# A change to a kernel

A Trainium2 kernel in raw Bass. Each change is traced through the code before it is run; then its result is given, and at the end why.

## The inputs

From the reference program:

~~~python
kernel_name = 'mk_xattn_ffn_d1_seqx_r8_2118c0'
~~~

The reference program's inputs, by name, type and shape:

~~~text
x: float32 [32, 64, 256]
ctx_512: float32 [32, 64, 64]
L0_ffn_router_w: float32 [64, 256]
L0_ffn_gate_up_proj: float32 [64, 128, 256]
L0_ffn_down_proj: float32 [64, 256, 64]
L0_ffn_shared_gate_w: float32 [64, 256]
L0_ffn_shared_up_w: float32 [64, 256]
L0_ffn_shared_down_w: float32 [256, 64]
L0_ffn_shared_expert_gate_w: float32 [1, 256]
~~~

## The kernel

This version passes the check below. Parts that the changes do not touch are left out, as marked.

~~~python
from contextlib import ExitStack
import concourse.bass as bass
from concourse import mybir
F32 = mybir.dt.float32
F32R = mybir.dt.float32r
BF16 = mybir.dt.bfloat16
I32 = mybir.dt.int32
U32 = mybir.dt.uint32
ALU = mybir.AluOpType
ACT = mybir.ActivationFunctionType
AX = mybir.AxisListType.X
P = 128
# ... lines 13 to 15 left out
T = B * S // P
# ... lines 17 to 50 left out
def live(s, lag, rounds):
    return not isinstance(s, int) or 0 <= s - lag < rounds
# ... lines 53 to 86 left out
            before=sb("before", [P, P], BF16),
# ... lines 88 to 103 left out
    before, ones, iota_e, list_base, dest = k["before"], k["ones"], k["iota_e"], k["list_base"], k["dest"]
# ... lines 105 to 249 left out
def route(nc, k, lists, ctx_):
    acc, w_fs, w_sd, mean, rstd, ident = k["acc"], k["w_fs"], k["w_sd"], k["mean"], k["rstd"], k["ident"]
    kvmask, pick, before, ones = k["kvmask"], k["pick"], k["before"], k["ones"]
    iota_e, list_base, dest, weights, chosen = k["iota_e"], k["list_base"], k["dest"], k["weights"], k["chosen"]
    esum = k["esum"]
    with ExitStack() as ctx:
# ... lines 256 to 261 left out
        UR, KV_DMAS = 4, 3
# ... lines 263 to 350 left out
        pe_l = Steps(sem("pe_l"), "logits")
        act_l = Steps(sem("act_l"), "logits")
# ... lines 353 to 360 left out
        pe_sh = Steps(sem("pe_sh"), "shared")
        dve_sh = Steps(sem("dve_sh"), "shared")
# ... lines 363 to 387 left out
        def _(act):
# ... lines 389 to 391 left out
            def load(s, u):
                if later(s, 1):
                    act.wait_ge(*pe_q.past(s - 1, "t"))
                x_t = acc[:, at(s), :].rearrange("p o (v g d) -> p g (o v) d", g=G, d=D)
                for c in range(2):
                    ins = nc.scalar.activation(q_tok[:, :, c, :].rearrange("p g (v d) -> p g v d", d=D), x_t,
                                               ACT.Identity, bias=shift[:, at(s)], scale=rstd[:, at(s)])
                ins.then_inc(*act_load.up("tokens"))
            def key_copy(s, u):
                act.wait_ge(*pe_key.past(s, "t"))
                if later(s, 2):
                    act.wait_ge(*dve_keys.past(s - 2, "spread"))
                nc.scalar.copy(key_t[u % 2][:, :], ps_key).then_inc(*act_key.up("copy"))
            def q_high(s, u):
                act.wait_ge(*pe_q.past(s, "t"))
                if later(s, 2):
                    act.wait_ge(*pe_t.past(s - 2, "t1"))
                    act.wait_ge(*pe_s.past(s - 2, "s3"))
                nc.scalar.copy(q_hi[u % 2][:, :, :, :], ps_qb).then_inc(*act_q.up("high"))
            def values(s, u):
                act.wait_ge(kv_loaded[u], (s - u) * (KV_DMAS * 16 // UR) + KV_DMAS * 16)
                if later(s, 2):
                    act.wait_ge(*pe_v.past(s - 2, "v1"))
                for c in range(2):
                    rows = slice(c * KS, (c + 1) * KS)
                    src = val_in[u][rows, :, :].rearrange("p b (v c d) -> p b v c d", c=2, d=D)[:, :, :, c, :]
                    ins = nc.scalar.copy(vals[u % 2][rows, :, c:KV:2, 0:D], src)
                ins.then_inc(*act_v.up("vals"))
            def exps(s, b):
                act.wait_ge(*pe_t.past(s, f"t{b}"))
                if later(s, 1):
                    act.wait_ge(*pe_v.past(s - 1, f"v{b}"))
                for h in range(2):
                    nc.scalar.activation(probs[b][:, 2 * h:2 * h + 2, :], ps_t[:, 2 * h:2 * h + 2, :],
                                         ACT.Exp, scale=SCALE).then_inc(*act_t.up(f"t{b}{'ab'[h]}"))
            def exps0(s, u):
                exps(s, 0)
            def exps1(s, u):
                exps(s, 1)
            def norm(s, u):
                act.wait_ge(*dve_mv.past(s, "mean"))
                nc.scalar.activation(ln_v[:, :], mv[:, 1:2], ACT.Ln, bias=eps[:, 0:1]).then_inc(*act_n.up("ln"))
                act.wait_ge(*act_n.past(s, "ln"))
                if later(s, 1):
                    act.wait_ge(*dve_n.past(s - 1, "shift"))
                nc.scalar.activation(rs2[:, :], ln_v[:, :], ACT.Exp, scale=-0.5).then_inc(*act_n.up("rstd"))
            def norm_row(s, u):
                act.wait_ge(*dve_n.past(s, "shift"))
                if later(s, UR):
                    act.wait_ge(scattered[u], (s - u) * (16 * TOPK // UR))
                nc.scalar.activation(row[u][:, 0:C], acc[:, at(s), :].rearrange("p o c -> p (o c)"),
                                     ACT.Identity, bias=shift2[:, 0:1], scale=rs_new[:, 0:1]
                                     ).then_inc(*act_row.up("row"))
            def h_copy(s, u):
                act.wait_ge(*pe_h.past(s, "h_t"))
                if later(s, 1):
                    act.wait_ge(*pe_l.past(s - 1, "logits"))
                nc.scalar.copy(h_t[:, :, :], ps_ht).then_inc(*act_h.up("h_t"))
            def logits(s, u):
                act.wait_ge(*pe_l.past(s, "logits"))
                if later(s, 1):
                    act.wait_ge(*dve_g.past(s - 1, "hid"))
                    act.wait_ge(*dve_lmax.past(s - 1, "nlmax"))
                nc.scalar.copy(lg[:, :], ps_lg).then_inc(*act_l.up("logits"))
            def gates(s, u):
                act.wait_ge(*act_l.past(s, "logits"))
                nc.scalar.activation(eg[:, 0:I], lg[:, E:E + I], ACT.Exp, scale=-1.0).then_inc(*act_g.up("e_gates"))
                nc.scalar.activation(eg[:, I:I + 1], lg[:, FS - 1:FS], ACT.Exp, scale=-1.0
                                     ).then_inc(*act_g.up("e_weight"))
                act.wait_ge(*act_g.past(s, "e_weight"))
                nc.scalar.activation(den[:, :], eg[:, :], ACT.Ln, bias=1.0).then_inc(*act_g.up("ln"))
                act.wait_ge(*act_g.past(s, "ln"))
                if later(s, 2):
                    act.wait_ge(*dve_sh.past(s - 2, "shared"))
                nc.scalar.activation(sig[u % 2][:, :], den[:, :], ACT.Exp, scale=-1.0).then_inc(*act_g.up("sig"))
            def choices(s, u):
                act.wait_ge(*dve_lmax.past(s, "nlmax"))
                if later(s, 1):
                    act.wait_ge(*dve_r.past(s - 1, "index"))
                nc.scalar.activation(ex[:, :], lg[:, 0:E], ACT.Exp, bias=nlmax[:, 0:1],
                                     accum_out=esum[:, at(s)]).then_inc(*act_e.up("exp"))
            def hid_copy(s, u):
                act.wait_ge(*pe_hid.past(s, "hid"))
                if later(s, 1):
                    act.wait_ge(*pe_sh.past(s - 1, "shared"))
                nc.scalar.copy(hid_t[:, :], ps_hid).then_inc(*act_hid.up("hid"))
            def step(s, u):
                if live(s, 1, T):
# ... lines 480 to 497 stand in the diff
                if live(s, 0, T):
                    load(s, u)
                if live(s, 1, T):
                    values(s - 1, (u - 1) % UR)
            pipelined(act, step, T, LAG, UR, 8)
        @block.tensor
        def _(pe):
            def key_t_(s, u):
                if later(s, 5):
                    pe.wait_ge(*act_hid.past(s - 5, "hid"))
                elif later(s, 1):
                    pe.wait_ge(*act_key.past(s - 1, "copy"))
                pe.wait_ge(*dve_load.past(s, "low"))
                pe.transpose(ps_key, key_hl[:, :, :].bitcast(F32), ident[:, :]).then_inc(*pe_key.up("t"))
            def q_t(s, u):
                if later(s, 1):
                    pe.wait_ge(*dve_q.past(s - 1, "low"))
                pe.wait_ge(*act_load.past(s, "tokens"))
                for g in range(G):
                    mm = pe.transpose(ps_q[:, g, :], q_tok[:, g, :, :], ident[:, :])
                mm.then_inc(*pe_q.up("t"))
            def scores(s, u, i):
                if i == 0:
                    pe.wait_ge(*dve_q.past(s, "low"))
                    pe.wait_ge(*dve_keys.past(s, "spread"))
                b, g2 = i // 2, i % 2
                if i >= 2:
                    pe.wait_ge(*dve_s.past(s, f"s{i - 2}"))
                elif later(s, 1):
                    pe.wait_ge(*dve_s.past(s - 1, f"s{i + 2}"))
                for part, q in ((0, q_hi[u % 2]), (1, q_lo[u % 2])):
                    mm = pe.matmul(ps_s[i % 2][:, :, :], q[:, b, 2 * g2:2 * g2 + 2, :],
                                   keys[u % 2][:, b, :, :], start=part == 0, stop=part == 1)
                mm.then_inc(*pe_s.up(f"s{i}"))
            def scores0(s, u):
                scores(s, u, 0)
            def scores1(s, u):
                scores(s, u, 1)
            def scores2(s, u):
                scores(s, u, 2)
            def scores3(s, u):
                scores(s, u, 3)
            def maxima_t(s, u):
                pe.wait_ge(*dve_s.past(s, "copy"))
                if later(s, 1):
                    pe.wait_ge(*dve_v.past(s - 1, "attn"))
                hold(pe, passed)
                pe.transpose(ps_max, negmax[:, :, :, :], ident[:, :]).then_inc(*pe_m.up("max"))
            def attend(s, u, b):
                if b == 0:
                    pe.wait_ge(*dve_m.past(s, "low"))
                if b == 1:
                    pe.wait_ge(*act_t.past(s, "t0b"))
                elif later(s, 1):
                    pe.wait_ge(*act_t.past(s - 1, "t1b"))
                for j in range(4):
                    kj = keys[u % 2][:, b, 2 * j:2 * j + 2, :]
                    o = ps_t[:, j, :]
                    pe.matmul(o, kj, q_hi[u % 2][:, b, :, :], start=True, stop=False)
                    pe.matmul(o, kj, q_lo[u % 2][:, b, :, :], start=False, stop=False)
                    for g2 in range(2):
                        c = (2 * b + g2) * KV + 2 * j
                        mm = pe.matmul(o[:, g2 * P:(g2 + 1) * P], pick[:, c:c + 2, :], negmax_t[:, :],
                                       start=False, stop=g2 == 1)
                mm.then_inc(*pe_t.up(f"t{b}"))
            def attend0(s, u):
                attend(s, u, 0)
            def attend1(s, u):
                attend(s, u, 1)
            def weigh(s, u, b):
                if b == 0:
                    pe.wait_ge(*act_v.past(s, "vals"))
                    pe.wait_ge(*dve_m.past(s, "low"))
                pe.wait_ge(*act_t.past(s, f"t{b}b"))
                for g2 in range(2):
                    for j in range(4):
                        mm = pe.matmul(ps_pv[:, 2 * b + g2, 2 * j:2 * j + 2, :],
                                       probs[b][:, j, g2 * P:(g2 + 1) * P], vals[u % 2][:, b, 2 * j:2 * j + 2, :],
                                       start=True, stop=True)
                mm.then_inc(*pe_v.up(f"v{b}"))
            def weigh0(s, u):
                weigh(s, u, 0)
            def weigh1(s, u):
                weigh(s, u, 1)
            def h_t_(s, u):
                pe.wait_ge(*act_row.past(s, "row"))
                if later(s, 1):
                    pe.wait_ge(*act_hid.past(s - 1, "hid"))
                if live(s, -4, T):
                    pe.wait_ge(*act_key.past(s + 4, "copy"))
                for c in range(CH):
                    mm = pe.transpose(ps_ht[:, c, :], row[u][:, c * P:(c + 1) * P], ident[:, :])
                mm.then_inc(*pe_h.up("h_t"))
            def logits(s, u):
                pe.wait_ge(*act_h.past(s, "h_t"))
                if later(s, 1):
                    pe.wait_ge(*dve_p.past(s - 1, "slot"))
                    pe.wait_ge(*dve_sh.past(s - 1, "shared"))
                for c in range(CH):
                    mm = pe.matmul(ps_lg, h_t[:, c, :], w_fs[:, c, :], start=c == 0, stop=c == CH - 1)
                mm.then_inc(*pe_l.up("logits"))
            def hidden_t(s, u):
                pe.wait_ge(*dve_g.past(s, "hid"))
                hold(pe, passed)
                pe.transpose(ps_hid, hid[:, :], ident[:, :]).then_inc(*pe_hid.up("hid"))
            def ranks(s, u):
                pe.wait_ge(*dve_r.past(s, "picked"))
                pe.wait_ge(*act_l.past(s, "logits"))
                pe.matmul(ps_rank, before[:, :], picked[u % 2][:, :], start=True, stop=False)
                pe.matmul(ps_rank, ones[:, :], chosen[:, u % 2, :], start=False, stop=True).then_inc(*pe_r.up("rank"))
            def shared(s, u):
                pe.wait_ge(*act_hid.past(s, "hid"))
                pe.matmul(ps_sh, hid_t[:, :], w_sd[:, :], start=True, stop=True).then_inc(*pe_sh.up("shared"))
# ... lines 611 to 641 stand in the diff
        @block.vector
        def _(dve):
            dve.memset(eps[:, :], EPS).then_inc(shift_made, 1)
            nc.vector.scalar_tensor_tensor(out=shift[:, :], in0=mean[:, :, 0], scalar=-1.0, in1=rstd[:, :],
                                           op0=ALU.mult, op1=ALU.mult).then_inc(shift_made, 1)
            def load(s, u):
                dve.wait_ge(kv_loaded[u], (s - u) * (KV_DMAS * 16 // UR) + KV_DMAS * 16)
                if later(s, 1):
                    dve.wait_ge(*pe_key.past(s - 1, "t"))
                dve.tensor_copy(key_hl[:, 0, :], key_in[u][:, :]).then_inc(*dve_load.up("high"))
                dve.wait_ge(*dve_load.past(s, "high"))
                dve.tensor_tensor(key_hl[:, 1, :], key_in[u][:, :], key_hl[:, 0, :].bitcast(F32),
                                  ALU.subtract).then_inc(*dve_load.up("low"))
            def q_low(s, u):
                if later(s, 2):
                    dve.wait_ge(*pe_t.past(s - 2, "t1"))
                    dve.wait_ge(*pe_s.past(s - 2, "s3"))
                dve.wait_ge(*act_q.past(s, "high"))
                dve.tensor_tensor(q_lo[u % 2][:, :, :, :], ps_qb, q_hi[u % 2][:, :, :, :].bitcast(F32),
                                  ALU.subtract).then_inc(*dve_q.up("low"))
            def spread(s, u):
                if later(s, 2):
                    dve.wait_ge(*pe_t.past(s - 2, "t1"))
                    dve.wait_ge(*pe_s.past(s - 2, "s3"))
                dve.wait_ge(*act_key.past(s, "copy"))
                src = key_t[u % 2][:, :].rearrange("p (b o t) -> p b o t", b=2, o=1).broadcast_to([P, 2, KV, KS])
                msk = kvmask[:, :].rearrange("p (a v o) -> p a v o", a=1, o=1).broadcast_to([P, 2, KV, KS])
                dve.tensor_tensor(keys[u % 2][:, :, :, :], src, msk, ALU.mult).then_inc(*dve_keys.up("spread"))
            def maximum(s, i):
                dve.wait_ge(*pe_s.past(s, f"s{i}"))
                if i == 0 and later(s, 1):
                    dve.wait_ge(*pe_m.past(s - 1, "max"))
                dve.tensor_reduce(negmax[:, 0, i, :], ps_s[i % 2][:, :, :], AX, ALU.max, negate=True
                                  ).then_inc(*dve_s.up(f"s{i}"))
            def maximum0(s, u):
                maximum(s, 0)
            def maximum1(s, u):
                maximum(s, 1)
            def maximum2(s, u):
                maximum(s, 2)
            def maximum3(s, u):
                maximum(s, 3)
            def maxima_copy(s, u):
                dve.wait_ge(*dve_s.past(s, "s3"))
                dve.tensor_copy(negmax[:, 1, :, :], negmax[:, 0, :, :]).then_inc(*dve_s.up("copy"))
            def maxima_split(s, u):
                dve.wait_ge(*pe_m.past(s, "max"))
                if later(s, 1):
                    dve.wait_ge(*pe_t.past(s - 1, "t1"))
                dve.tensor_copy(negmax_t[:, :], ps_max).then_inc(*dve_m.up("high"))
                dve.wait_ge(*dve_m.past(s, "high"))
                dve.tensor_tensor(negmax_t[32:64, :], ps_max[32:64, :], negmax_t[32:64, :].bitcast(F32),
                                  ALU.subtract).then_inc(*dve_m.up("low"))
            def divide(s, u):
                dve.wait_ge(*pe_v.past(s, "v1"))
                dve.reciprocal(rden[:, :, :], ps_pv[:, :, :, D]).then_inc(*dve_v.up("recip"))
                dve.wait_ge(*dve_v.past(s, "recip"))
                for b in range(2):
                    for g in range(2):
                        rows = slice(g * S, (g + 1) * S)
                        o = attn[b * S:(b + 1) * S, :].rearrange("p (v h g d) -> p h v g d", h=2, g=2, d=D)
                        r = rden[rows, 2 * b:2 * b + 2, :].rearrange("p h (v o) -> p h v o", o=1)
                        ins = dve.tensor_tensor(o[:, :, :, g, :], ps_pv[rows, 2 * b:2 * b + 2, :, 0:D],
                                                r.broadcast_to([S, 2, KV, D]), ALU.mult)
                ins.then_inc(*dve_v.up("attn"))
            def residual(s, u):
                x_t = acc[:, at(s), :].rearrange("p o c -> p (o c)")
                dve.wait_ge(*act_load.past(s, "tokens"))
                dve.wait_ge(*dve_v.past(s, "attn"))
                dve.tensor_tensor(x_t, x_t, attn[:, :], ALU.add).then_inc(*dve_x.up("sum"))
            def statistics(s, u):
                dve.wait_ge(*dve_x.past(s, "sum"))
                hold(dve, passed)
                dve.bn_stats(st[:, :], acc[:, at(s), :].rearrange("p o c -> p (o c)")).then_inc(*dve_st.up("stats"))
            def variance(s, u):
                dve.wait_ge(*dve_st.past(s, "stats"))
                if later(s, 1):
                    dve.wait_ge(*dve_n.past(s - 1, "shift"))
                hold(dve, passed)
                dve.bn_aggr(mv[:, :], st[:, :]).then_inc(*dve_mv.up("mean"))
            def norm(s, u):
                dve.wait_ge(*act_n.past(s, "rstd"))
                if later(s, 1):
                    dve.wait_ge(*act_row.past(s - 1, "row"))
                na, nb = newton[:, 0:1], newton[:, 1:2]
                dve.scalar_tensor_tensor(out=na, in0=mv[:, 1:2], scalar=EPS, in1=rs2[:, :],
                                         op0=ALU.add, op1=ALU.mult).then_inc(*dve_n.up("a"))
                dve.wait_ge(*dve_n.past(s, "a"))
                dve.scalar_tensor_tensor(out=nb, in0=na, scalar=-0.5, in1=rs2[:, :],
                                         op0=ALU.mult, op1=ALU.mult).then_inc(*dve_n.up("b"))
                dve.wait_ge(*dve_n.past(s, "b"))
                dve.scalar_tensor_tensor(out=rs_new[:, :], in0=nb, scalar=1.5, in1=rs2[:, :],
                                         op0=ALU.add, op1=ALU.mult).then_inc(*dve_n.up("rstd"))
                dve.wait_ge(*dve_n.past(s, "rstd"))
                dve.scalar_tensor_tensor(out=shift2[:, :], in0=mv[:, 0:1], scalar=-1.0, in1=rs_new[:, :],
                                         op0=ALU.mult, op1=ALU.mult).then_inc(*dve_n.up("shift"))
            def logit_max(s, u):
                dve.wait_ge(*act_l.past(s, "logits"))
                if later(s, 1):
                    dve.wait_ge(*act_e.past(s - 1, "exp"))
                dve.tensor_reduce(nlmax[:, :], lg[:, 0:E], AX, ALU.max, negate=True).then_inc(*dve_lmax.up("nlmax"))
            def hidden(s, u):
                dve.wait_ge(*act_g.past(s, "sig"))
                dve.tensor_tensor(silu[:, :], lg[:, E:E + I], sig[u % 2][:, 0:I], ALU.mult
                                  ).then_inc(*dve_g.up("silu"))
                dve.wait_ge(*dve_g.past(s, "silu"))
                if later(s, 1):
                    dve.wait_ge(*pe_hid.past(s - 1, "hid"))
                dve.tensor_tensor(hid[:, :], silu[:, :], lg[:, E + I:E + 2 * I], ALU.mult).then_inc(*dve_g.up("hid"))
            def choose(s, u):
                dve.wait_ge(*act_e.past(s, "exp"))
                hold(dve, passed)
                dve.max(top_e[:, :], ex[:, :]).then_inc(*dve_r.up("top_e"))
                dve.wait_ge(*dve_r.past(s, "top_e"))
                hold(dve, passed)
                dve.match_replace(marked[:, :], top_e[:, :], ex[:, :], -1.0).then_inc(*dve_r.up("marked"))
                dve.max_index(idx[:, :], top_e[:, :], ex[:, :]).then_inc(*dve_r.up("index"))
                dve.wait_ge(*dve_r.past(s, "marked"))
                if later(s, 2):
                    dve.wait_ge(*pe_r.past(s - 2, "rank"))
                dve.tensor_scalar(picked[u % 2][:, :], marked[:, :], 0.0, None, ALU.is_lt).then_inc(*dve_r.up("picked"))
                dve.tensor_copy(weights[:, at(s), :].rearrange("p o k -> p (o k)"), top_e[:, :]
                                ).then_inc(*dve_r.up("weights"))
                dve.wait_ge(*dve_r.past(s, "index"))
                dve.tensor_copy(row[u][:, C:C + TOPK], idx[:, :]).then_inc(*dve_r.up("idx"))
                dve.tensor_copy(row[u][:, C + TOPK:ROW], dest[:, at(s), :].rearrange("p o k -> p (o k)")
                                ).then_inc(*dve_r.up("dest"))
                dve.wait_ge(*dve_r.past(s, "picked"))
                if later(s, 1):
                    dve.wait_ge(*pe_r.past(s - 1, "rank"))
                dve.tensor_tensor(chosen[:, 1 - u % 2, :], chosen[:, u % 2, :], picked[u % 2][:, :], ALU.add
                                  ).then_inc(*dve_r.up("chosen"))
            def places(s, u):
                dve.wait_ge(*pe_r.past(s, "rank"))
                dve.wait_ge(*pe_sh.past(s, "shared"))
                dve.tensor_tensor(slot[:, :], ps_rank, list_base[:, :], ALU.add).then_inc(*dve_p.up("slot"))
                dve.wait_ge(*dve_p.past(s, "slot"))
                dve.tensor_tensor(placed[:, :], slot[:, :], picked[u % 2][:, :], ALU.mult).then_inc(*dve_p.up("placed"))
                dve.wait_ge(*dve_p.past(s, "placed"))
                hold(dve, passed)
                dve.max(posf[:, :], placed[:, :]).then_inc(*dve_p.up("posf"))
                dve.wait_ge(*dve_p.past(s, "posf"))
                if later(s, UR):
                    dve.wait_ge(scattered[u], (s - u) * (16 * TOPK // UR))
                dve.tensor_copy(pos[u][:, :], posf[:, :]).then_inc(*dve_p.up("pos"))
            def shared(s, u):
                dve.wait_ge(*pe_sh.past(s, "shared"))
                dve.wait_ge(*pe_r.past(s, "rank"))
                x_t = acc[:, at(s), :].rearrange("p o c -> p (o c)")
# ... lines 791 to 808 stand in the diff
                    logit_max(s - 5, (u - 5) % UR)
                if live(s, 2, T):
                    maximum2(s - 2, (u - 2) % UR)
                if live(s, 4, T):
                    variance(s - 4, (u - 4) % UR)
                if live(s, 5, T):
# ... lines 815 to 833 stand in the diff
            for u in range(2):
                pool.memset(vals[u][:, :, :, :], 0.0).then_inc(zeroed, 1)
            pool.wait_ge(zeroed, 2)
            for u in range(2):
                for c in range(2):
                    ins = pool.memset(vals[u][c * KS:(c + 1) * KS, :, c:KV:2, D:D + 1], 1.0)
            ins.then_inc(zeroed, 1)
            def step(s, u):
                pool.wait_ge(*dve_p.past(s, "pos"))
                hold(pool, passed)
                for j in range(TOPK):
                    pool.indirect_dma_start(
                        out=lists, out_offset=bass.IndirectOffsetOnAxis(ap=pos[u][:, j:j + 1], axis=0),
                        in_=row[u][:, :], in_offset=None).then_inc(scattered[u], 16)
            pipelined(pool, step, T, 0, UR, UR)
            for u in range(UR):
                pool.wait_ge(scattered[u], T // UR * TOPK * 16)
def experts(nc, k, lists, results):
    w_gu, w_dn, ident, ones, chosen = k["w_gu"], k["w_dn"], k["ident"], k["ones"], k["chosen"]
    with ExitStack() as ctx:
        def sb(name, shape, dt=F32):
            return ctx.enter_context(nc.sbuf_tensor(f"experts_{name}", shape, dt))
        def sem(name):
            return ctx.enter_context(nc.semaphore(f"experts_{name}"))
        def psum(name, shape):
            return ctx.enter_context(nc.psum_tensor(f"experts_{name}", shape, F32))
        U = 8
        LAG = 4
        rows = [sb(f"rows{u}", [P, ROW]) for u in range(U)]
        rows_t = [sb(f"rows_t{u}", [P, CH, P]) for u in range(2)]
        silu = [sb(f"silu{u}", [P, I]) for u in range(2)]
        hid = [sb(f"hid{u}", [P, I]) for u in range(2)]
        hid_t = [sb(f"hid_t{u}", [I, P]) for u in range(2)]
        made = [sb(f"made{u}", [P, C]) for u in range(U)]
        junk = sb("junk", [P, U, TOPK])
        goes_f = sb("goes_f", [P, U])
        goes = [sb(f"goes{u}", [P, 1], I32) for u in range(U)]
        ps_t = [psum(f"ps_t{u}", [P, CH, P]) for u in range(2)]
        ps_gu = [psum(f"ps_gu{u}", [P, 2 * I]) for u in range(2)]
        ps_h = [psum(f"ps_h{u}", [I, P]) for u in range(2)]
        ps_o = [psum(f"ps_o{u}", [P, C]) for u in range(2)]
        tile_row = sb("tile_row", [1, TILES], I32)
        tile_exp = sb("tile_exp", [1, TILES + 2 * U], I32)
        tile_exp_f = sb("tile_exp_f", [P, TILES])
        steps16 = sb("steps16", [E, T])
        upto = sb("upto", [E, E], BF16)
        iota_j = sb("iota_j", [E, TILES])
        iota_j128 = sb("iota_j128", [1, TILES])
        list_start = sb("list_start", [E, 1])
        exp_id = sb("exp_id", [E, P])
        onesf = sb("onesf", [E, P])
        cnt = sb("cnt", [E, 1])
        fits = sb("fits", [E, T])
        tiles = sb("tiles", [E, 1])
        tiles_b = sb("tiles_b", [E, 1], BF16)
        ends = sb("ends", [E, 1])
        begins = sb("begins", [E, 1])
        ended = sb("ended", [E, TILES])
        own = sb("own", [E, TILES])
        where = sb("where", [E, 1])
        where2 = sb("where2", [E, 1])
        where_r = sb("where_r", [E, P])
        trow = sb("trow", [1, TILES])
        passed = sem("passed")
        const = sem("const")
        const_chain = sem("const_chain")
        pe_tab = Steps(sem("pe_tab"), "count", "ends", "row", "expert")
        dve_tab = Steps(sem("dve_tab"), "count", "fits", "tiles", "tiles_b", "ends", "begins", "ended", "own",
                        "where", "where2", "where_r", "exp_f", "exp", "trow", "row", "recip", "probs", "total",
                        "recip2", "weights")
        loaded = [sem(f"loaded{u}") for u in range(U)]
        stored = [sem(f"stored{u}") for u in range(U)]
        pe_t = Steps(sem("pe_t"), "t")
        act_t = Steps(sem("act_t"), "t")
        pe_gu = Steps(sem("pe_gu"), "gu")
        act_s = Steps(sem("act_s"), "silu")
        dve_h = Steps(sem("dve_h"), "hid")
        pe_h = Steps(sem("pe_h"), "h")
        dve_t = Steps(sem("dve_t"), "h")
        pe_o = Steps(sem("pe_o"), "o")
# ... lines 914 to 942 left out
        def _(sp):
# ... lines 944 to 953 left out
            def begin(s):
                sp.load(row_regs, tile_row[0:1, bass.ds(s, U)])
            pipelined(sp, step, TILES, 0, U, U, begin)
        @block.tensor
        def _(pe):
# ... lines 959 to 966 left out
            def begin(s):
                pe.load(exp_regs, tile_exp[0:1, bass.ds(s, LAG + U - 1)])
# ... lines 969 to 1148 left out
~~~

## The check

Each version is built for the chip and then run in the instruction-level simulator with its race detector on. The run must end, and the outputs must be finite and agree with the reference within bounds. A version can fail by a data race, a semaphore race, a deadlock, NaN or inf, wrong values, a read of memory that it has not written, or a refusal by the build. The simulator fills memory that was never written with NaN and refuses most reads of bytes that still belong to an earlier tile.

## Change 1, to the kernel above

~~~diff
--- before.py
+++ after.py
@@ -480,18 +480,18 @@
                     key_copy(s - 1, (u - 1) % UR)
                 if live(s, 5, T):
                     h_copy(s - 5, (u - 5) % UR)
-                    logits(s - 5, (u - 5) % UR)
-                    gates(s - 5, (u - 5) % UR)
                 if live(s, 3, T):
                     exps0(s - 3, (u - 3) % UR)
                 if live(s, 5, T):
+                    logits(s - 5, (u - 5) % UR)
+                    gates(s - 5, (u - 5) % UR)
                     choices(s - 5, (u - 5) % UR)
                 if live(s, 3, T):
                     exps1(s - 3, (u - 3) % UR)
+                if live(s, 1, T):
+                    q_high(s - 1, (u - 1) % UR)
                 if live(s, 5, T):
                     hid_copy(s - 5, (u - 5) % UR)
-                if live(s, 1, T):
-                    q_high(s - 1, (u - 1) % UR)
                 if live(s, 4, T):
                     norm(s - 4, (u - 4) % UR)
                     norm_row(s - 4, (u - 4) % UR)
@@ -611,31 +611,32 @@
             def step(s, u):
                 if live(s, 1, T):
                     key_t_(s - 1, (u - 1) % UR)
+                if live(s, 3, T):
+                    maxima_t(s - 3, (u - 3) % UR)
+                if live(s, 5, T):
+                    h_t_(s - 5, (u - 5) % UR)
+                if live(s, 1, T):
                     q_t(s - 1, (u - 1) % UR)
                 if live(s, 2, T):
                     scores0(s - 2, (u - 2) % UR)
                 if live(s, 3, T):
-                    maxima_t(s - 3, (u - 3) % UR)
-                if live(s, 5, T):
-                    h_t_(s - 5, (u - 5) % UR)
+                    attend0(s - 3, (u - 3) % UR)
                 if live(s, 2, T):
                     scores1(s - 2, (u - 2) % UR)
                 if live(s, 5, T):
                     logits(s - 5, (u - 5) % UR)
                 if live(s, 3, T):
-                    attend0(s - 3, (u - 3) % UR)
+                    attend1(s - 3, (u - 3) % UR)
                 if live(s, 2, T):
                     scores2(s - 2, (u - 2) % UR)
                 if live(s, 3, T):
-                    attend1(s - 3, (u - 3) % UR)
+                    weigh0(s - 3, (u - 3) % UR)
                 if live(s, 2, T):
                     scores3(s - 2, (u - 2) % UR)
+                if live(s, 3, T):
+                    weigh1(s - 3, (u - 3) % UR)
                 if live(s, 5, T):
                     hidden_t(s - 5, (u - 5) % UR)
-                if live(s, 3, T):
-                    weigh0(s - 3, (u - 3) % UR)
-                    weigh1(s - 3, (u - 3) % UR)
-                if live(s, 5, T):
                     ranks(s - 5, (u - 5) % UR)
                     shared(s - 5, (u - 5) % UR)
             pipelined(pe, step, T, LAG, UR, 8)
@@ -791,18 +792,21 @@
                 dve.scalar_tensor_tensor(out=x_t, in0=ps_sh, scalar=sig[u % 2][:, I:I + 1], in1=x_t,
                                          op0=ALU.mult, op1=ALU.add).then_inc(*dve_sh.up("shared"))
             def step(s, u):
-                if live(s, 6, T):
-                    shared(s - 6, (u - 6) % UR)
                 if live(s, 4, T):
                     divide(s - 4, (u - 4) % UR)
                 if live(s, 3, T):
                     maxima_split(s - 3, (u - 3) % UR)
+                if live(s, 6, T):
+                    shared(s - 6, (u - 6) % UR)
+                    places(s - 6, (u - 6) % UR)
                 if live(s, 2, T):
                     maximum0(s - 2, (u - 2) % UR)
                 if live(s, 4, T):
                     residual(s - 4, (u - 4) % UR)
                 if live(s, 2, T):
                     maximum1(s - 2, (u - 2) % UR)
+                if live(s, 0, T):
+                    load(s, u)
                 if live(s, 4, T):
                     statistics(s - 4, (u - 4) % UR)
                 if live(s, 5, T):
@@ -815,19 +819,14 @@
                     hidden(s - 5, (u - 5) % UR)
                 if live(s, 2, T):
                     maximum3(s - 2, (u - 2) % UR)
+                    maxima_copy(s - 2, (u - 2) % UR)
                 if live(s, 5, T):
                     choose(s - 5, (u - 5) % UR)
-                if live(s, 2, T):
-                    maxima_copy(s - 2, (u - 2) % UR)
                 if live(s, 1, T):
                     q_low(s - 1, (u - 1) % UR)
                     spread(s - 1, (u - 1) % UR)
                 if live(s, 4, T):
                     norm(s - 4, (u - 4) % UR)
-                if live(s, 5, T):
-                    places(s - 5, (u - 5) % UR)
-                if live(s, 0, T):
-                    load(s, u)
             pipelined(dve, step, T, LAG, UR, 8)
         @block.gpsimd
         def _(pool):
~~~

### Trace

1. Hunks in order.
- ACT step: `logits`, `gates` go after `exps0`; `q_high` goes before `hid_copy`. Touches lg, eg, den, sig, q_hi, act_l, act_g, act_q.
- PE step: `maxima_t` and `h_t_` go ahead of `q_t`; attend0/1 and weigh0/1 interleave earlier with the scores. Touches ps_max, ps_ht, ps_t, ps_pv.
- DVE step, start: `shared(s - 6)` follows `maxima_split`; `places` is now at lag 6; `load(s)` moves to mid-step.
- DVE step, end: `maxima_copy` moves before `choose`; the old `places(s - 5)` and `load` go.
No instruction or wait is removed.

2. ACT hunk, a trip with every stage live, numbered σ=20 as if T (here 16) were larger: key_copy(19), h_copy(15), exps0(17), logits(15), gates(15), choices(15), exps1(17), q_high(19), hid_copy(15), norm/norm_row(16), load(20), values(19). Can exps0(17) starve logits? It needs t0 of 17 and v0 of 16. PE issues attend0(17) before logits(15), so both arrive. `choices` needs nlmax(15), which DVE makes after maximum1, load and statistics. None of those needs choices(15). q_high(19) waits t1 of 17, and attend1(17) needs only t0b from exps0. No cycle.

3. PE order: key_t_(19), maxima_t(17), h_t_(15), q_t(19), scores0(18), attend0(17), scores1, logits(15), attend1, scores2, weigh0, scores3, weigh1, hidden_t(15), ranks, shared. Does early maxima_t block? It needs copy(17), DVE step 19, and `dve_v.past(s - 1, "attn")` for 16. divide(16) opens DVE step 20 and needs v1 of 16 from PE step 19. h_t_ needs row(15) and hid(14), both ACT step 19, and copy(19), ACT's first item. It closes.

4. PSUM. The allocations are left out, but waits and shapes show sharing. Could maxima_t hit an open read? ps_pv is guarded by attn(16). weigh0(17) waits `dve_m.past(s, "low")`, so the split has finished reading ps_max and, in DVE order, divide(16) has finished too.
ps_q is G=4 by 128 fp32, a full 2 KiB bank, so the maxima_t/q_t swap puts no second tensor there. The Trainium skill's bank × quadrant rule bears on ps_q, which PE, ACT and DVE all access, and on the other groups.
ps_t: attend0 waits t1b of 16, attend1 waits t0b of 17.
ps_key/ps_ht/ps_hid: h_t_ waits copy(19) and hid(14); logits waits h_t(15) before hidden_t writes. Closed by those lines.

5. `places` at lag 6. Is picked still valid? For tile 14 the slot is picked[0]; choose(15) writes picked[1] later in step 20, and choose(16) writes picked[0] in step 21, after places(14), whose wait for "placed" shows its read of picked done. Its reads of ps_rank wait rank(14) and shared(14), issued in PE step 19. Then logits(15) waits slot(14) and shared(14), which DVE reaches right after maxima_split(17); that split needs maxima_t(17), ahead of logits on PE. Thus the moved wait makes no cycle, and the bank of ps_lg, ps_rank and ps_sh is read out before it is rewritten.

6. Does swapping shared before places disturb a count? dve_sh and dve_p are separate Steps; places keeps slot, placed, posf, pos. maxima_copy still follows s3, so dve_s keeps s0..s3, copy. Counts agree.

7. Scatter and edges. places(14) has u=2; it waits scattered[2] for earlier uses, (14−2)·(16·TOPK/4) = 48·TOPK, three tiles of 16·TOPK (2, 6, 10). Correct. Row idx and dest for 14 were written in step 19, before pos. norm_row(16) in step 20 waits the scatter of 12, whose places ran in DVE step 18. Last tile: places(T−1) runs at step T+5, where `shared(s - 6)` already ran its last tile. At σ=6, tile 0 is first for both. The body of `pipelined` is left out, but the lag-6 call is served in the original.

8. Rest of DVE: load(20) waits `pe_key.past(s - 1, "t")` for 19, PE's first item, so key_hl is free; kv_loaded guards key_in. The SP waits are left out; an earlier read frees key_in sooner. maximum2 needs scores2, after attend1 and exps0; hidden needs sig from gates; maximum3 needs scores3, which precedes weigh1. choose(15) needs exp(15) and rank(14). q_low(19) needs q_high(19). norm(16) needs ACT norm, after hid_copy(15), whose hidden_t needs hid(15), earlier on DVE. No cycle.

9. Double buffers: q_hi, q_lo and keys of 19 share parity with 17; their writers wait t1 and s3 of 17. vals of 19 waits v1 of 17. sig of 15 waits shared(13), done in DVE step 19. lg of 15 waits hid(14) and nlmax(14); ex of 15 waits index(14). All guards moved with their functions.

10. Weighing: the riskiest new access is places one step later against the reuse of the ps_lg bank, closed by `pe.wait_ge(*dve_p.past(s - 1, "slot"))` with the dve_sh wait. No fault is found; the forecast is a pass, with residual doubt for the unseen `pipelined`, `hold` and SP code.

Verdict before the run: it passes the check (chance of passing: 91 in 100).

### Result

The version passed the check.

## Why change 1 passed

A near version deadlocked:

~~~text
DeadlockException: Deadlock detected!
simulate(): machine quiescent with 41 timeline(s) still parked — deadlock:
  core 0 I-1785: parked on SemWait { wait: SyncWait { sync_type: semaphore, id: 145, ant_name: Some("route_act_t"), wait_mode: sem_ge_imm, wait_value: Some(2), wait_reg: None }, receive_overhead_ns: 29 }
  core 0 I-1803: parked on Devi
~~~

From that version to this one:

~~~diff
--- before.py
+++ after.py
@@ -479,5 +479,4 @@
                 if live(s, 1, T):
                     key_copy(s - 1, (u - 1) % UR)
-                    q_high(s - 1, (u - 1) % UR)
                 if live(s, 5, T):
                     h_copy(s - 5, (u - 5) % UR)
@@ -487,8 +486,10 @@
                     logits(s - 5, (u - 5) % UR)
                     gates(s - 5, (u - 5) % UR)
+                    choices(s - 5, (u - 5) % UR)
                 if live(s, 3, T):
                     exps1(s - 3, (u - 3) % UR)
+                if live(s, 1, T):
+                    q_high(s - 1, (u - 1) % UR)
                 if live(s, 5, T):
-                    choices(s - 5, (u - 5) % UR)
                     hid_copy(s - 5, (u - 5) % UR)
                 if live(s, 4, T):
@@ -613,10 +614,10 @@
                 if live(s, 3, T):
                     maxima_t(s - 3, (u - 3) % UR)
+                if live(s, 5, T):
+                    h_t_(s - 5, (u - 5) % UR)
                 if live(s, 1, T):
                     q_t(s - 1, (u - 1) % UR)
                 if live(s, 2, T):
                     scores0(s - 2, (u - 2) % UR)
-                if live(s, 5, T):
-                    h_t_(s - 5, (u - 5) % UR)
                 if live(s, 3, T):
                     attend0(s - 3, (u - 3) % UR)
@@ -633,9 +634,8 @@
                 if live(s, 2, T):
                     scores3(s - 2, (u - 2) % UR)
-                if live(s, 5, T):
-                    hidden_t(s - 5, (u - 5) % UR)
                 if live(s, 3, T):
                     weigh1(s - 3, (u - 3) % UR)
                 if live(s, 5, T):
+                    hidden_t(s - 5, (u - 5) % UR)
                     ranks(s - 5, (u - 5) % UR)
                     shared(s - 5, (u - 5) % UR)
@@ -816,6 +816,4 @@
                 if live(s, 4, T):
                     variance(s - 4, (u - 4) % UR)
-                if live(s, 1, T):
-                    q_low(s - 1, (u - 1) % UR)
                 if live(s, 5, T):
                     hidden(s - 5, (u - 5) % UR)
@@ -826,4 +824,5 @@
                     choose(s - 5, (u - 5) % UR)
                 if live(s, 1, T):
+                    q_low(s - 1, (u - 1) % UR)
                     spread(s - 1, (u - 1) % UR)
                 if live(s, 4, T):
~~~

Among other waits, the pass rests on tile s's queries having a place in the step order where their old buffer is free. `q_high` writes `q_hi[u % 2]`, which `attend1` of tile s−2 reads, so it waits `act.wait_ge(*pe_t.past(s - 2, "t1"))`. That `attend1` waits `pe.wait_ge(*act_t.past(s, "t0b"))`, which `exps0` of the same tile raises on ACT. In one step, `exps0(s - 3)` and `q_high(s - 1)` meet on exactly that tile: for step 3, `q_high` of tile 2 needs t1 of tile 0, and `exps0` of tile 0 makes it possible. So `exps0` must stand ahead of `q_high`.

The printed order keeps this: `exps0`, `logits`, `gates`, `choices`, `exps1`, then `q_high`. The kernel before the change had `q_high` even later, after `hid_copy`.

The near version put `q_high` straight after `key_copy`, ahead of `exps0`. ACT then stops at t1 while PE stops at t0b. The message fits: I-1785 waits `route_act_t` at 2, the value of t0b for the first tile, likely `attend1` of tile 0. The rule comes from the code's waits and the in-order ACT queue; the Trainium skill calls ScalarE strict FIFO.

On a chip. No chip run of this version is shown, and a pass in the simulator leaves that open.

The trace in hindsight. The forecast was right. Step 2 decided it: "q_high(19) waits t1 of 17, and attend1(17) needs only t0b from exps0", with `exps0` listed before `q_high`. That is the edge the near version reversed. The recount holds: 48·TOPK is 12·(16·TOPK/4). Step 4 guessed bank sharing, since the PSUM allocations are left out; steps 7 and 8 leaned on the unprinted `pipelined` and SP lines. The pass settles those doubts for the simulator's check. Step 10 named the later `places` as riskiest; the near run shows the order of `q_high` and `exps0` to be the tighter place.

To carry over. When a stage is moved within an in-order engine's step, follow each of its waits through the other engine's producer, and check that this producer does not in turn wait for a stage now queued behind the moved one.
